# A change to a kernel

A Trainium2 kernel in raw Bass. Each change is traced through the code before it is run; then its result is given, and at the end why.

## The inputs

From the reference program:

~~~python
kernel_name = 'mk_flamingo_gated_d1_seqx_r4_05d586'
~~~

The reference program's inputs, by name, type and shape:

~~~text
x: float32 [16, 128, 256]
ctx_1024: float32 [16, 128, 256]
fside_BxS2_0: float32 [16, 128]
itok_BxS2_0_7: int32 [16, 128]
mask_BxS2_bf0: bool [16, 128]
g_xattn: float32 [1]
g_ffn: float32 [1]
L0_xattn_Wq: float32 [256, 256]
L0_xattn_Wk_b: float32 [8, 256, 256]
L0_xattn_Wv_b: float32 [8, 256, 256]
L0_xattn_Wo: float32 [256, 256]
L0_xattn_bo: float32 [256]
L0_ffn_w_router: float32 [256]
L0_ffn_W_qkv: float32 [768, 256]
L0_ffn_W_out: float32 [256, 256]
L0_ffn_g1: float32 [256]
L0_ffn_g2: float32 [256]
L0_ffn_W1: float32 [682, 256]
L0_ffn_W2: float32 [682, 256]
L0_ffn_W3: float32 [256, 682]
~~~

## The kernel

This version passes the check below. Parts that the changes do not touch are left out, as marked.

~~~python
import numpy as np
import concourse.bass as bass
from concourse import mybir
from contextlib import ExitStack
F32 = mybir.dt.float32
BF16 = mybir.dt.bfloat16
I32 = mybir.dt.int32
U32 = mybir.dt.uint32
U8 = mybir.dt.uint8
ALU = mybir.AluOpType
ACT = mybir.ActivationFunctionType
AX = mybir.AxisListType
P = 128
B = 16
D = 256
KC = D // P
H = 16
HD = D // H
G = 4
C = H // G
SLOT = P // G
E = 8
NTILE = B + E
DFF = 682
FC = 6
DFFP = FC * P
NEG = -float(2 ** 100)
SCALE = 1.0 / float(HD) ** 0.5
LN_EPS = 1e-5
RMS_EPS = 1e-6
NS = 2
NB = B // NS
UN = 4
def at_least(eng, sem, n):
    if not (isinstance(n, int) and n == 0):
        eng.wait_ge(sem, n)
def turns(eng, n, body):
    body(0)
    with eng.Fori(1, n) as i:
        body(i)
def build(nc, x, ctx_in, times, times_t, bucket_t, pad, pad_t, g_x, g_f, wq, wkv, wo, bo,
          w_router, wqkv_t, wout_t, g1, g2, w1t, w2t, w3t, out):
    stack = ExitStack()
    with stack:
        def sb(name, shape, dt=F32):
            return stack.enter_context(nc.sbuf_tensor(name, shape, dt))
        def pair(name, shape, dt=F32):
            return [sb(f"{name}{s}", shape, dt) for s in range(NS)]
        def sem(name):
            return stack.enter_context(nc.semaphore(name))
        def sems(name, n=NS):
            return [sem(f"{name}{s}") for s in range(n)]
        token_of_slot = nc.dram_tensor("token_of_slot", [NTILE * P, 1], F32, kind="Internal").ap()
        kv_sorted = nc.dram_tensor("kv_sorted", [NTILE * P, 2 * D], F32, kind="Internal").ap()
        ident = sb("ident", [P, P])
        ident_b = sb("ident_b", [P, P], BF16)
        ones_b = sb("ones_b", [P, P], BF16)
        before_b = sb("before_b", [P, P], BF16)
# ... lines 59 to 124 left out
        q_rstd = pair("q_rstd", [P, 1])
        neg_l = pair("neg_l", [P, P], BF16)
        neg_t = pair("neg_t", [P, P], BF16)
        mask_a = pair("mask_a", [P, P])
        mask_b = pair("mask_b", [P, P])
# ... lines 130 to 160 left out
        banks = [stack.enter_context(nc.psum_tensor(f"bank{i}", [P, 512], F32)) for i in range(8)]
        def bank(s, g):
            return banks[4 * s + g]
        bucket_loaded = sem("bucket_loaded")
        small_loaded = sem("small_loaded")
# ... lines 166 to 213 left out
        max_in_psum = sems("max_in_psum")
        q_aug_ready = sems("q_aug_ready")
        scores_t_ready = sems("scores_t_ready")
        probs_ready = sems("probs_ready")
# ... lines 218 to 238 left out
        def _(sp):
# ... lines 240 to 243 left out
            def load_x(s, it):
                sp.dma_start(x_sb[s][:, :], x[bass.ds(NS * it + s, 1), :, :].rearrange("a p d -> (a p) d")
                             ).then_inc(x_loaded[s], 16)
            for s in range(NS):
                load_x(s, 0)
            def store_tiles(i):
                for j in range(UN):
                    sp.wait_ge(kv_copied[j], i + 1)
                    sp.dma_start(kv_sorted[bass.ds((UN * i + j) * P, P), :], tile_kv[j][:, :]).then_inc(kv_stored[j], 16)
            turns(sp, NTILE // UN, store_tiles)
            def half(it, s, has_x, has_z, more):
                if has_z:
                    sp.wait_ge(out_ready[s], it)
                    sp.dma_start(out[bass.ds(NS * (it - 1) + s, 1), :, :].rearrange("a p d -> (a p) d"), y_out[s][:, :]
                                 ).then_inc(out_stored[s], 16)
                if has_x and more:
                    sp.wait_ge(x_bias_ready[s], it + 1)
                    sp.wait_ge(xn_ready[s], it + 1)
                    load_x(s, it + 1)
            def rows(it, first=False, last=False, more=True):
                for s in range(NS):
                    half(it, s, not last, not first, more)
            rows(0, first=True)
            with sp.Fori(1, NB - 1) as it:
                rows(it)
            rows(NB - 1, more=False)
            rows(NB, last=True)
            for s in range(NS):
                sp.wait_ge(out_stored[s], 16 * NB)
# ... lines 273 to 275 left out
        def _(pool):
# ... lines 277 to 306 left out
            pool.iota(tile_marks[:, :], pattern=[[P, B]], base=0, channel_multiplier=0,
                      allow_small_or_imprecise_dtypes=True)
            pool.iota(tile_ids[:, :], pattern=[[1, NTILE]], base=0, channel_multiplier=0,
                      allow_small_or_imprecise_dtypes=True)
            pool.tensor_copy(ident_b[:, :], ident[:, :]).then_inc(consts_ready, 1)
            pool.wait_ge(consts_ready, 1)
            pool.wait_ge(table_zeroed, 16)
# ... lines 314 to 329 left out
            def hold():
                pool.wait_ge(table_ready, 1)
            def carry(n):
                at_least(pool, pool_carried, n)
                pool.tensor_tensor(pool_held[:, :], neg_half[0:1, 0:1], neg_half[0:1, 0:1], ALU.add).then_inc(pool_carried, 1)
            def gather_tiles(i):
                hold()
                for j in range(UN):
                    at_least(pool, ctx_gathered[j], 16 * i)
                pool.tensor_copy(tile_index[:, :], table_cols[:, bass.ds(UN * i, UN)]).then_inc(index_ready, 1)
                for j in range(UN):
                    pool.wait_ge(index_ready, i + 1)
                    at_least(pool, ctx_turned[j], i)
                    carry(UN * i + j)
                    pool.indirect_dma_start(out=tile_ctx[j][:, :], out_offset=None, in_=ctx_in,
                                            in_offset=bass.IndirectOffsetOnAxis(ap=tile_index[:, j:j + 1], axis=0)
                                            ).then_inc(ctx_gathered[j], 16)
            turns(pool, NTILE // UN, gather_tiles)
            def gather_kv(s, it):
                pool.tensor_copy(kv_index[s][:, :], slot_u[:, bass.ds(NS * it + s, 1)]).then_inc(kv_index_ready[s], 1)
                pool.wait_ge(kv_index_ready[s], it + 1)
                carry(NTILE + NS * it + s)
                pool.indirect_dma_start(out=kv_raw[s][:, :], out_offset=None, in_=kv_sorted,
                                        in_offset=bass.IndirectOffsetOnAxis(ap=kv_index[s][:, 0:1], axis=0)
                                        ).then_inc(kv_gathered[s], 16)
            def spread_kv(s, it):
                pool.tensor_copy(k_pad[s][:, :, 0:HD], kv_raw[s][:, 0:D].rearrange("p (h d) -> p h d", h=H)
                                 ).then_inc(k_pad_ready[s], 1)
                pool.tensor_copy(v1[s][:, :, 0:HD], kv_raw[s][:, D:2 * D].rearrange("p (h d) -> p h d", h=H)
                                 ).then_inc(v1_ready[s], 1)
            def add_bias(s, it):
                pool.wait_ge(x_loaded[s], 16 * it + 16)
                at_least(pool, x1_ready[s], it)
                pool.tensor_tensor(x_bias[s][:, :], x_sb[s][:, :], bias_row[:, :], ALU.add).then_inc(x_bias_ready[s], 1)
            def power(s, it, k):
                if k == 0:
                    at_least(pool, h2_ready[s], it)
                pool.wait_ge(pow_asked[s], 3 * it + k + 1)
                if k == 0:
                    pool.wait_ge(kv_gathered[s], 16 * it + 16)
                    at_least(pool, k_in_psum[s], 2 * it)
                    at_least(pool, pv_ready[s], 2 * it)
                pool.tensor_tensor(pow_out[s][:, :], pow_in[s][:, :], neg_half[:, :], ALU.pow).then_inc(pow_ready[s], 1)
            for j in range(UN):
                pool.wait_ge(kv_stored[j], 16 * (NTILE // UN))
            for s in range(NS):
                gather_kv(s, 0)
            pool.wait_ge(weights_ready, 1)
            def half(it, s, has_x, y_it, more):
                if has_x:
                    power(s, it, 0)
                    spread_kv(s, it)
                    add_bias(s, it)
                    if more:
                        hold()
                        pool.wait_ge(v1_ready[s], it + 1)
                        gather_kv(s, it + 1)
                if y_it is not None:
                    power(1 - s, y_it, 2)
                if has_x:
                    power(s, it, 1)
            def rows(it, first=False, last=False, more=True):
                half(it, 0, not last, None if first else it - 1, more)
                if not last:
                    half(it, 1, True, it, more)
            rows(0, first=True)
            with pool.Fori(1, NB - 1) as it:
                rows(it)
            rows(NB - 1, more=False)
            rows(NB, last=True)
        @block.scalar
        def _(act):
            act.dma_start(gates_raw[:, 0:1], g_x.rearrange("(a n) -> a n", a=1).to_broadcast([P, 1])).then_inc(small_loaded, 16)
            act.dma_start(gates_raw[:, 1:2], g_f.rearrange("(a n) -> a n", a=1).to_broadcast([P, 1])).then_inc(small_loaded, 16)
            act.dma_start(g1_col[:, :], g1).then_inc(small_loaded, 16)
            act.dma_start(g2_col[:, :], g2).then_inc(small_loaded, 16)
            act.dma_start(time_cols[:, :], times_t).then_inc(small_loaded, 16)
            act.dma_start(pad_cols[:, :], pad_t).then_inc(small_loaded, 16)
            act.dma_start(router_row[:, :], w_router.rearrange("(a n) -> a n", a=1).to_broadcast([P, D])).then_inc(small_loaded, 16)
            act.dma_start(bias_row[:, :], bo.rearrange("(a n) -> a n", a=1).to_broadcast([P, D])).then_inc(small_loaded, 16)
            act.dma_start(time_rows[:, :], times.rearrange("(a b) t -> a (b t)", a=1).to_broadcast([P, B * P])).then_inc(rows_loaded, 16)
            act.dma_start(pad_rows[:, :], pad.rearrange("(a b) t -> a (b t)", a=1).to_broadcast([P, B * P])).then_inc(rows_loaded, 16)
            act.dma_start(raw_q[:, :, :], wq.rearrange("(k p) n -> p k n", p=P)).then_inc(weights_loaded, 16)
            act.dma_start(raw_qkv[:, :, :], wqkv_t.rearrange("(k p) n -> p k n", p=P)).then_inc(weights_loaded, 16)
            act.dma_start(w1_pad[:, :, 0:DFF], w1t.rearrange("(k p) n -> p k n", p=P)).then_inc(weights_loaded, 16)
            act.dma_start(w2_pad[:, :, 0:DFF], w2t.rearrange("(k p) n -> p k n", p=P)).then_inc(weights_loaded, 16)
            act.dma_start(w3_pad[:, 0:FC - 1, :], w3t[0:(FC - 1) * P, :].rearrange("(k p) n -> p k n", p=P)).then_inc(weights_loaded, 16)
            act.wait_ge(dve_const, 1)
            for g in range(G):
                for dst, src in ((wo_pad, wo), (wout_pad, wout_t)):
                    act.dma_start(dst[SLOT * g:SLOT * g + HD, :, :],
                                  src.rearrange("(c g j) n -> g j c n", c=C, g=G)[g]).then_inc(weights_loaded, 16)
            act.dma_start(w3_pad[0:DFF - (FC - 1) * P, FC - 1, :], w3t[(FC - 1) * P:DFF, :]).then_inc(weights_loaded, 16)
            act.wait_ge(small_loaded, 16 * 8)
            act.activation(gates[:, :], gates_raw[:, :], ACT.Tanh).then_inc(gates_ready, 1)
            def copy_tiles(i):
                for j in range(UN):
                    act.wait_ge(ctx_turned[j], i + 1)
                    act.activation(tile_ctx_t[j % 2][:, :, :], banks[j % 2][:, 0:D].rearrange("p (k m) -> p k m", k=KC),
                                   ACT.Copy).then_inc(ctx_t_ready[j], 1)
            turns(act, NTILE // UN, copy_tiles)
            def three(t):
                return t.rearrange("p (k m) -> p k m", k=KC)
            def copy_xn(s, it):
                act.wait_ge(xn_in_psum[s], it + 1)
                act.activation(xn_t[s][:, :, :], three(bank(s, 0)[:, 0:D]), ACT.Copy).then_inc(xn_t_ready[s], 1)
            def copy_q(s, u):
                act.wait_ge(q_in_psum[s], u + 1)
                act.activation(q_t[s][:, :, :], bank(s, 1)[:, :].rearrange("p (c m) -> p c m", c=C),
                               ACT.Copy).then_inc(q_t_ready[s], 1)
            def copy_k(s, u):
                act.wait_ge(k_in_psum[s], u + 1)
                act.activation(k_t[s][:, :, :], bank(s, 2)[:, :].rearrange("p (c m) -> p c m", c=C),
                               ACT.Identity, bias=minus_one_rows[:, 0:1]).then_inc(k_t_ready[s], 1)
            def copy_v(s, it):
                act.wait_ge(v_in_psum[s], it + 1)
                act.activation(v2[s][:, :, 0:HD], bank(s, 3)[:, 0:D].rearrange("p (h d) -> p h d", h=H),
                               ACT.Copy).then_inc(v2_ready[s], 1)
            def exponentials(s, u):
                act.wait_ge(scores_t_ready[s], u + 1)
                for g in range(G):
                    act.activation(probs[s][:, g, :, :], bank(s, g)[:, :].rearrange("p (c m) -> p c m", c=C),
                                   ACT.Exp, scale=SCALE).then_inc(probs_ready[s], 1)
            def copy_h(s, it):
                act.wait_ge(h_in_psum[s], it + 1)
                act.activation(h_t[s][:, :, :], three(bank(s, 3)[:, 0:D]), ACT.Copy).then_inc(h_t_ready[s], 1)
            def copy_h2(s, it):
                act.wait_ge(h2_in_psum[s], it + 1)
                act.activation(h2_t[s][:, :, :], three(bank(s, 0)[:, 0:D]), ACT.Copy).then_inc(h2_t_ready[s], 1)
            def tanh_half(s, it):
                act.wait_ge(ff_a_ready[s], it + 1)
                act.activation(tanh_a[s][:, 0:512], bank(s, 1)[:, :], ACT.Tanh, scale=0.5)
                act.activation(tanh_a[s][:, 512:DFFP], bank(s, 2)[:, 0:DFFP - 512], ACT.Tanh, scale=0.5
                               ).then_inc(tanh_ready[s], 1)
            def half(it, s, has_x, y_it):
                t = 1 - s
                if y_it is not None:
                    copy_q(t, 2 * y_it + 1)
                    copy_k(t, 2 * y_it + 1)
                if has_x:
                    copy_xn(s, it)
                if y_it is not None:
                    copy_v(t, y_it)
                if has_x:
                    copy_k(s, 2 * it)
                    copy_q(s, 2 * it)
                if y_it is not None:
                    exponentials(t, 2 * y_it + 1)
                if has_x:
                    exponentials(s, 2 * it)
                if y_it is not None:
                    copy_h2(t, y_it)
                    tanh_half(t, y_it)
                if has_x:
                    copy_h(s, it)
            def rows(it, first=False, last=False):
                half(it, 0, not last, None if first else it - 1)
                if not last:
                    half(it, 1, True, it)
            rows(0, first=True)
            with act.Fori(1, NB) as it:
                rows(it)
            rows(NB, last=True)
        @block.tensor
        def _(pe):
            pe.wait_ge(consts_ready, 1)
            pe.wait_ge(onehot_ready, 1)
            pe.matmul(banks[6][:, 0:P], before_b[:, :], onehot_b[:, :, :], start=True, stop=True)
            pe.matmul(banks[7][:, 0:P], ones_b[:, :], onehot_b[:, :, :], start=True, stop=True).then_inc(counts_ready, 1)
            pe.wait_ge(table_loaded, 16)
            pe.transpose(banks[5][:, 0:NTILE], table_rows[:, :], ident[0:NTILE, 0:NTILE]).then_inc(table_turned, 1)
            def turn(dst, src):
                for k in range(KC):
                    ins = pe.transpose(dst[:, k * P:(k + 1) * P], src[:, k * P:(k + 1) * P], ident[:, :])
                return ins
            def turn_tile(j, i):
                pe.wait_ge(ctx_gathered[j], 16 * i + 16)
                turn(banks[j % 2], tile_ctx[j]).then_inc(ctx_turned[j], 1)
            def project_tile(j, i):
                expert = nc.tensor.value_load(expert_i[0:1, bass.ds(UN * i + j, 1)], min_val=0, max_val=E - 1)
                pe.wait_ge(ctx_t_ready[j], i + 1)
                at_least(pe, kv_copied[j], i)
                for k in range(KC):
                    ins = pe.matmul(banks[2 + j][:, :], tile_ctx_t[j % 2][:, k, :],
                                    wkv_sb[:, k, bass.ds(expert, 1), :].rearrange("p a n -> p (a n)"),
                                    start=(k == 0), stop=(k == KC - 1))
                ins.then_inc(kv_in_psum[j], 1)
            pe.wait_ge(wkv_loaded, 16)
            pe.wait_ge(experts_ready, 1)
            pe.wait_ge(table_ready, 1)
            def tiles(i):
                turn_tile(0, i)
                for j in range(UN):
                    if j + 1 < UN:
                        if j + 1 >= 2:
                            pe.wait_ge(ctx_t_ready[j - 1], i + 1)
                        turn_tile(j + 1, i)
                    project_tile(j, i)
            turns(pe, NTILE // UN, tiles)
            def turn_xn(s, it):
                pe.wait_ge(xn_ready[s], it + 1)
                turn(bank(s, 0), xn[s]).then_inc(xn_in_psum[s], 1)
            def project_pad(dst, w, act_t):
                for c in range(C):
                    for k in range(KC):
                        ins = pe.matmul(dst[:, c * P:(c + 1) * P], w[:, k, c * P:(c + 1) * P], act_t[:, k, :],
                                        start=(k == 0), stop=(k == KC - 1))
                return ins
            def turn_k(s, it):
                pe.wait_ge(k_pad_ready[s], it + 1)
                for c in range(C):
                    ins = pe.transpose(bank(s, 2)[:, c * P:(c + 1) * P],
                                       k_pad[s][:, G * c:G * c + G, :].rearrange("p g w -> p (g w)"), ident[:, :])
                ins.then_inc(k_in_psum[s], 1)
            def q_layer1(s, it):
                pe.wait_ge(xn_t_ready[s], it + 1)
                project_pad(bank(s, 1), wq_pad, xn_t[s]).then_inc(q_in_psum[s], 1)
            def head(t, c, g):
                return t[SLOT * g:SLOT * g + SLOT, c, :]
            def four(m):
                return m[:, :].unsqueeze(1).to_broadcast([P, C, P])
            def scores(s, u):
                pe.wait_ge(masks_ready[s], u + 1)
                pe.wait_ge(q_t_ready[s], u + 1)
                pe.wait_ge(k_t_ready[s], u + 1)
                for g in range(G):
                    pe.matmul(bank(s, g)[:, :].rearrange("p (c m) -> p c m", c=C), ident_b[:, :], four(neg_l[s]),
                              start=True, stop=False, skip_group_check=True)
                for c in range(C):
                    for g in range(G):
                        ins = pe.matmul(bank(s, g)[:, c * P:(c + 1) * P], head(q_t[s], c, g), head(k_t[s], c, g),
                                        start=False, stop=(c == C - 1), skip_group_check=True)
                ins.then_inc(scores_ready[s], 1)
            def turn_max(s, u):
                pe.wait_ge(max_ready[s], u + 1)
                for c in range(C):
                    ins = pe.transpose(bank(s, 0)[:, c * P:(c + 1) * P],
                                       max_pad[s][:, c, :, :].rearrange("p g w -> p (g w)"), ident[:, :])
                ins.then_inc(max_in_psum[s], 1)
            def scores_turned(s, u):
                for g in (1, 2, 3, 0):
                    if g == 0:
                        pe.wait_ge(q_aug_ready[s], u + 1)
                    pe.matmul(bank(s, g)[:, :].rearrange("p (c m) -> p c m", c=C), ident_b[:, :], four(neg_t[s]),
                              start=True, stop=False, skip_group_check=True)
                for c in range(C):
                    for g in range(G):
                        ins = pe.matmul(bank(s, g)[:, c * P:(c + 1) * P], head(k_t[s], c, g), head(q_aug[s], c, g),
                                        start=False, stop=(c == C - 1), skip_group_check=True)
                ins.then_inc(scores_t_ready[s], 1)
            def weigh_values(s, u, v):
                pe.wait_ge(probs_ready[s], G * u + G)
                for c in range(C):
                    for g in range(G):
                        ins = pe.matmul(bank(s, 0)[SLOT * g:SLOT * g + SLOT, c * P:(c + 1) * P], v[s][:, G * c + g, :],
                                        probs[s][:, g, c, :], start=True, stop=True)
                ins.then_inc(pv_ready[s], 1)
            def mix_heads(s, u, w):
                pe.wait_ge(attn_t_ready[s], u + 1)
                for c in range(C):
                    ins = pe.matmul(bank(s, 2)[:, 0:D], attn_t[s][:, c, :], w[:, c, :], start=(c == 0), stop=(c == C - 1))
                ins.then_inc(mixed_ready[s], 1)
            def turn_score(s, it):
                pe.wait_ge(score_ready[s], it + 1)
                pe.transpose(bank(s, 0)[:, 0:P], score_wide[s][:, :], ident[:, :]).then_inc(score_in_psum[s], 1)
            def turn_h(s, it):
                pe.wait_ge(h_ready[s], it + 1)
                turn(bank(s, 3), h[s]).then_inc(h_in_psum[s], 1)
            def q_and_k_layer2(s, it):
                pe.wait_ge(h_t_ready[s], it + 1)
                project_pad(bank(s, 1), wq2_pad, h_t[s]).then_inc(q_in_psum[s], 1)
                project_pad(bank(s, 2), wk2_pad, h_t[s]).then_inc(k_in_psum[s], 1)
            def v_layer2(s, it):
                for k in range(KC):
                    ins = pe.matmul(bank(s, 3)[:, 0:D], h_t[s][:, k, :], wv2[:, k, :], start=(k == 0), stop=(k == KC - 1))
                ins.then_inc(v_in_psum[s], 1)
            def turn_h2(s, it):
                pe.wait_ge(h2_ready[s], it + 1)
                turn(bank(s, 0), h2[s]).then_inc(h2_in_psum[s], 1)
            def ff_place(s, n, first, second):
                return (bank(s, first)[:, n * P:(n + 1) * P] if n < 4 else bank(s, second)[:, (n - 4) * P:(n - 3) * P])
            def ff_up(s, w, first, second, chunks, done=None):
                for n in chunks:
                    for k in range(KC):
                        ins = pe.matmul(ff_place(s, n, first, second), w[:, k, n * P:(n + 1) * P], h2_t[s][:, k, :],
                                        start=(k == 0), stop=(k == KC - 1))
                if done is not None:
                    ins.then_inc(done[s], 1)
            def ff_down(s, it, chunks):
                pe.wait_ge(hidden_ready[s], it + 1)
                for n in chunks:
                    ins = pe.matmul(bank(s, 3)[:, 0:D], hidden[s][:, n * P:(n + 1) * P], w3_pad[:, n, :],
                                    start=(n == 0), stop=(n == FC - 1), skip_group_check=True)
                if chunks[-1] == FC - 1:
                    ins.then_inc(ff_ready[s], 1)
            pe.wait_ge(weights_ready, 1)
            pe.wait_ge(consts_ready, 1 + 2 * NS)
            def half(it, s, has_x, y_it, has_z):
                t = 1 - s
                has_y = y_it is not None
                if has_y:
                    q_and_k_layer2(t, y_it)
                if has_x:
                    if has_z:
                        pe.wait_ge(hidden_ready[s], it)
                    turn_xn(s, it)
                    turn_k(s, it)
                if has_y:
                    v_layer2(t, y_it)
                if has_x:
                    q_layer1(s, it)
                if has_y:
                    pe.wait_ge(v2_ready[t], y_it + 1)
                    scores(t, 2 * y_it + 1)
                if has_x:
                    scores(s, 2 * it)
                if has_y:
                    turn_max(t, 2 * y_it + 1)
                    scores_turned(t, 2 * y_it + 1)
                if has_x:
                    turn_max(s, 2 * it)
                    scores_turned(s, 2 * it)
                if has_y:
                    weigh_values(t, 2 * y_it + 1, v2)
                if has_x:
                    pe.wait_ge(v1_ready[s], it + 1)
                    weigh_values(s, 2 * it, v1)
                if has_y:
                    mix_heads(t, 2 * y_it + 1, wout_pad)
                if has_z:
                    ff_down(s, it - 1, range(4))
                if has_x:
                    mix_heads(s, 2 * it, wo_pad)
                if has_y:
                    turn_h2(t, y_it)
                if has_z:
                    ff_down(s, it - 1, range(4, FC))
                if has_y:
                    pe.wait_ge(h2_t_ready[t], y_it + 1)
                    ff_up(t, w1_pad, 1, 2, range(FC), ff_a_ready)
                    ff_up(t, w2_pad, 3, 0, range(4))
                if has_x:
                    turn_h(s, it)
                    turn_score(s, it)
                if has_y:
                    ff_up(t, w2_pad, 3, 0, range(4, FC), ff_b_ready)
            def rows(it, first=False, last=False):
                half(it, 0, not last, None if first else it - 1, not first)
                if not last:
                    half(it, 1, True, it, not first)
            rows(0, first=True)
            with pe.Fori(1, NB) as it:
                rows(it)
            rows(NB, last=True)
            ff_down(1, NB - 1, range(FC))
        @block.vector
        def _(dve):
            dve.memset(wo_pad[:, :, :], 0.0)
            dve.memset(wout_pad[:, :, :], 0.0)
            dve.memset(w3_pad[:, FC - 1, :], 0.0).then_inc(dve_const, 1)
            dve.wait_ge(bucket_loaded, 16)
            for e in range(E):
                ins = dve.tensor_scalar(onehot[:, e, :], bucket_i[:, :], float(e), None, ALU.is_equal)
            ins.then_inc(route, 1)
            dve.wait_ge(route, 1)
            dve.tensor_copy(onehot_b[:, :, :], onehot[:, :, :]).then_inc(onehot_ready, 1)
            dve.wait_ge(consts_ready, 1)
            dve.wait_ge(counts_ready, 1)
            flat = "p e b -> p (e b)"
            dve.tensor_tensor_scan(totals_scan[:, :, :].rearrange(flat), scan_keep[:, :, :].rearrange(flat),
                                   banks[7][:, 0:P], 0.0, ALU.mult, ALU.add).then_inc(route, 1)
            dve.wait_ge(route, 2)
            dve.tensor_tensor(over[:, :, :], totals_scan[:, :, B - 1:B].to_broadcast([P, E, B]),
                              tile_marks[:, :].unsqueeze(1).to_broadcast([P, E, B]), ALU.is_gt).then_inc(route, 1)
            dve.tensor_tensor(rank[:, :, :].rearrange(flat), totals_scan[:, :, :].rearrange(flat), banks[7][:, 0:P],
                              ALU.subtract).then_inc(route, 1)
            dve.wait_ge(route, 4)
            dve.tensor_tensor(rank[:, :, :].rearrange(flat), rank[:, :, :].rearrange(flat), banks[6][:, 0:P],
                              ALU.add).then_inc(route, 1)
            dve.tensor_reduce(tiles_e[:, :], over[:, :, :], AX.X, ALU.add).then_inc(route, 1)
            dve.wait_ge(route, 6)
            dve.tensor_tensor_scan(tiles_end[:, :], ones_e[:, :], tiles_e[:, :], 0.0, ALU.mult, ALU.add).then_inc(route, 1)
            dve.wait_ge(route, 7)
            dve.tensor_tensor(tiles_base[:, :], tiles_end[:, :], tiles_e[:, :], ALU.subtract).then_inc(route, 1)
            dve.tensor_tensor(past[:, :, :], tiles_end[0:1, :].unsqueeze(1).to_broadcast([1, NTILE, E]),
                              tile_ids[0:1, :].unsqueeze(2).to_broadcast([1, NTILE, E]), ALU.is_le).then_inc(route, 1)
            dve.wait_ge(route, 9)
            dve.scalar_tensor_tensor(rank[:, :, :], tiles_base[:, :].unsqueeze(2).to_broadcast([P, E, B]), float(P),
                                     rank[:, :, :], ALU.mult, ALU.add).then_inc(route, 1)
            dve.tensor_reduce(expert_f[:, :], past[:, :, :], AX.X, ALU.add).then_inc(route, 1)
            dve.wait_ge(route, 11)
            dve.tensor_tensor(rank[:, :, :], rank[:, :, :], onehot[:, :, :], ALU.mult).then_inc(route, 1)
            dve.tensor_scalar(expert_i[:, :], expert_f[:, :], float(E - 1), None, ALU.min).then_inc(experts_ready, 1)
            dve.wait_ge(route, 12)
            dve.tensor_reduce(slot_f[:, :], rank[:, :, :].rearrange("p e b -> p b e"), AX.X, ALU.add).then_inc(route, 1)
            dve.wait_ge(route, 13)
            dve.tensor_copy(slot_u[:, :], slot_f[:, :]).then_inc(slots_ready, 1)
            for t in (wq_pad, wq2_pad, wk2_pad):
                dve.memset(t[:, :, :], 0.0)
            for t in (w1_pad, w2_pad):
                ins = dve.memset(t[:, :, DFF:DFFP], 0.0)
            ins.then_inc(dve_const, 1)
            dve.wait_ge(dve_const, 2)
            dve.wait_ge(weights_loaded, 16 * (6 + 2 * G))
            dve.wait_ge(small_loaded, 16 * 8)
            def padded(t, k):
                return t[:, k, :].rearrange("p (h w) -> p h w", h=H)[:, :, 0:HD]
            def heads(t):
                return t.rearrange("p (h d) -> p h d", h=H)
            for k in range(KC):
                dve.tensor_copy(padded(wq_pad, k), heads(raw_q[:, k, :]))
                dve.tensor_scalar(padded(wq2_pad, k), heads(raw_qkv[:, k, 0:D]), g1_col[:, k:k + 1], None, ALU.mult)
                dve.tensor_scalar(padded(wk2_pad, k), heads(raw_qkv[:, k, D:2 * D]), g1_col[:, k:k + 1], None, ALU.mult)
                dve.tensor_scalar(wv2[:, k, :], raw_qkv[:, k, 2 * D:3 * D], g1_col[:, k:k + 1], None, ALU.mult)
                dve.tensor_scalar(w1_pad[:, k, 0:DFF], w1_pad[:, k, 0:DFF], g2_col[:, k:k + 1], None, ALU.mult)
                dve.tensor_scalar(w2_pad[:, k, 0:DFF], w2_pad[:, k, 0:DFF], g2_col[:, k:k + 1], None, ALU.mult)
            dve.wait_ge(rows_loaded, 32)
            dve.tensor_scalar(open_rows[:, :], pad_rows[:, :], -NEG, NEG, ALU.mult, ALU.add)
            dve.tensor_scalar(open_cols[:, :], pad_cols[:, :], -NEG, NEG, ALU.mult, ALU.add)
            dve.wait_ge(gates_ready, 1)
            dve.tensor_scalar(bias_row[:, :], bias_row[:, :], gates[:, 0:1], None, ALU.mult).then_inc(weights_ready, 1)
            dve.wait_ge(weights_ready, 1)
            dve.wait_ge(table_turned, 1)
            dve.tensor_copy(table_cols[:, :], banks[5][:, 0:NTILE]).then_inc(table_ready, 1)
            def copy_tiles(i):
                for j in range(UN):
                    dve.wait_ge(kv_in_psum[j], i + 1)
                    at_least(dve, kv_stored[j], 16 * i)
                    dve.tensor_copy(tile_kv[j][:, :], banks[2 + j][:, :]).then_inc(kv_copied[j], 1)
            turns(dve, NTILE // UN, copy_tiles)
            X_STEPS, Y_STEPS, Z_STEPS = 15, 8, 2
            ROW_STEPS = X_STEPS + Y_STEPS + Z_STEPS
            base, count = [0] * NS, [0] * NS
            def step(s, ins):
                count[s] += 1
                ins.then_inc(dve_step[s], 1)
            def last_step(s):
                dve.wait_ge(dve_step[s], base[s] + count[s])
            def moments(s, src):
                step(s, dve.bn_stats(stats[s][:, :], src))
                last_step(s)
                dve.memset(dve_held[:, :], 0.0)
                step(s, dve.bn_aggr(mean_var[s][:, :], stats[s][:, :]))
                last_step(s)
                step(s, dve.tensor_scalar(pow_in[s][:, 0:1], mean_var[s][:, 1:2], LN_EPS, None, ALU.add))
                last_step(s)
                dve.scalar_tensor_tensor(pow_in[s][:, 1:2], pow_in[s][:, 0:1], RMS_EPS, mean_var[s][:, 1:2],
                                         ALU.mult, ALU.add).then_inc(pow_asked[s], 1)
            def time_masks(s, it):
                b = NS * it + s
                t_row = time_rows[:, bass.ds(b * P, P)]
                t_col = time_cols[:, bass.ds(b, 1)]
                step(s, dve.scalar_tensor_tensor(neg_l[s][:, :], t_row, t_col, open_rows[:, bass.ds(b * P, P)],
                                                 ALU.is_le, ALU.mult))
                dve.tensor_scalar(neg_t[s][:, :], t_row, t_col, open_cols[:, bass.ds(b, 1)], ALU.is_ge, ALU.mult
                                  ).then_inc(masks_ready[s], 1)
                last_step(s)
                step(s, dve.tensor_reduce(any_open[s][:, :], neg_l[s][:, :], AX.X, ALU.max))
            def normalise_x(s, it):
                dve.wait_ge(pow_ready[s], 3 * it + 1)
                last_step(s)
                step(s, dve.scalar_tensor_tensor(q_rstd[s][:, :], any_open[s][:, :], 0.0, pow_out[s][:, 0:1],
                                                 ALU.is_equal, ALU.mult))
                last_step(s)
                dve.tensor_scalar(xn[s][:, :], x_sb[s][:, :], mean_var[s][:, 0:1], q_rstd[s][:, 0:1],
                                  ALU.subtract, ALU.mult).then_inc(xn_ready[s], 1)
            def maxima(s, u):
                dve.wait_ge(scores_ready[s], u + 1)
                for g in range(G):
                    ins = dve.tensor_reduce(max_pad[s][:, :, g, HD], bank(s, g)[:, :].rearrange("p (c m) -> p c m", c=C),
                                            AX.X, ALU.max)
                ins.then_inc(max_ready[s], 1)
            def join_max(s, u):
                dve.wait_ge(max_in_psum[s], u + 1)
                dve.tensor_tensor(q_aug[s][:, :, :], bank(s, 0)[:, :].rearrange("p (c m) -> p c m", c=C), q_t[s][:, :, :],
                                  ALU.add).then_inc(q_aug_ready[s], 1)
            def divide(s, u):
                dve.wait_ge(pv_ready[s], u + 1)
                step(s, dve.transpose(mixed_blocks[s][:, :, :].rearrange("p h w -> p (h w)"), bank(s, 0)[:, :]))
                last_step(s)
                step(s, dve.reciprocal(denom[s][:, :].unsqueeze(2), mixed_blocks[s][:, :, HD:HD + 1]))
                last_step(s)
                step(s, dve.tensor_tensor(attn_blocks[s][:, :, 0:HD], mixed_blocks[s][:, :, 0:HD],
                                          denom[s][:, :].unsqueeze(2).to_broadcast([P, H, HD]), ALU.mult))
                last_step(s)
                dve.transpose(attn_t[s][:, :, :].rearrange("p c m -> p (c m)"),
                              attn_blocks[s][:, :, :].rearrange("p h w -> p (h w)")).then_inc(attn_t_ready[s], 1)
            def residual1(s, it):
                dve.wait_ge(mixed_ready[s], 2 * it + 1)
                dve.wait_ge(x_bias_ready[s], it + 1)
                at_least(dve, out_ready[s], it)
                step(s, dve.scalar_tensor_tensor(x1[s][:, :], bank(s, 2)[:, 0:D], gates[:, 0:1], x_bias[s][:, :],
                                                 ALU.mult, ALU.add))
                last_step(s)
                dve.memset(dve_held[:, :], 0.0).then_inc(x1_ready[s], 1)
            def normalise_x1(s, it):
                dve.wait_ge(pow_ready[s], 3 * it + 2)
                step(s, dve.tensor_scalar(y[s][:, :], x1[s][:, :], mean_var[s][:, 0:1], pow_out[s][:, 0:1],
                                          ALU.subtract, ALU.mult))
                dve.tensor_scalar(h[s][:, :], x1[s][:, :], mean_var[s][:, 0:1], pow_out[s][:, 1:2],
                                  ALU.subtract, ALU.mult).then_inc(h_ready[s], 1)
                last_step(s)
                step(s, dve.tensor_tensor_reduce(junk[s][:, :], y[s][:, :], router_row[:, :], 1.0, 0.0, ALU.mult,
                                                 ALU.add, score[s][:, 0:1]))
                last_step(s)
                dve.tensor_copy(score_wide[s][:, :], score[s][:, 0:1].to_broadcast([P, P])).then_inc(score_ready[s], 1)
            def rank_masks(s, it):
                dve.wait_ge(score_in_psum[s], it + 1)
                row, col = bank(s, 0)[:, 0:P], score[s][:, 0:1]
                dve.scalar_tensor_tensor(mask_a[s][:, :], row, col, later_neg[:, :], ALU.is_le, ALU.mult)
                step(s, dve.tensor_scalar(mask_b[s][:, :], row, col, NEG, ALU.is_lt, ALU.mult))
                last_step(s)
                step(s, dve.tensor_tensor(neg_l[s][:, :], mask_a[s][:, :], mask_b[s][:, :], ALU.min))
                last_step(s)
                dve.scalar_tensor_tensor(mask_a[s][:, :], row, col, earlier_neg[:, :], ALU.is_ge, ALU.mult)
                step(s, dve.tensor_scalar(mask_b[s][:, :], row, col, NEG, ALU.is_gt, ALU.mult))
                last_step(s)
                dve.tensor_tensor(neg_t[s][:, :], mask_a[s][:, :], mask_b[s][:, :], ALU.min).then_inc(masks_ready[s], 1)
            def residual2(s, it):
                dve.wait_ge(mixed_ready[s], 2 * it + 2)
                step(s, dve.tensor_tensor(x2[s][:, :], bank(s, 2)[:, 0:D], y[s][:, :], ALU.add))
                last_step(s)
                step(s, dve.tensor_tensor_reduce(junk[s][:, :], x2[s][:, :], x2[s][:, :], 1.0 / D, 0.0, ALU.mult,
                                                 ALU.add, score[s][:, 0:1]))
                last_step(s)
                dve.tensor_scalar(pow_in[s][:, :], score[s][:, 0:1].to_broadcast([P, 2]), RMS_EPS, None, ALU.add
                                  ).then_inc(pow_asked[s], 1)
            def normalise_x2(s, it):
                dve.wait_ge(pow_ready[s], 3 * it + 3)
                dve.tensor_scalar(h2[s][:, :], x2[s][:, :], pow_out[s][:, 0:1], None, ALU.mult).then_inc(h2_ready[s], 1)
            def swiglu(s, it):
                dve.wait_ge(tanh_ready[s], it + 1)
                dve.scalar_tensor_tensor(silu_a[s][:, 0:512], tanh_a[s][:, 0:512], 1.0, bank(s, 1)[:, :], ALU.add, ALU.mult)
                step(s, dve.scalar_tensor_tensor(silu_a[s][:, 512:DFFP], tanh_a[s][:, 512:DFFP], 1.0,
                                                 bank(s, 2)[:, 0:DFFP - 512], ALU.add, ALU.mult))
                dve.wait_ge(ff_b_ready[s], it + 1)
                last_step(s)
                dve.scalar_tensor_tensor(hidden[s][:, 0:512], bank(s, 3)[:, :], 0.5, silu_a[s][:, 0:512], ALU.mult, ALU.mult)
                dve.scalar_tensor_tensor(hidden[s][:, 512:DFFP], bank(s, 0)[:, 0:DFFP - 512], 0.5, silu_a[s][:, 512:DFFP],
                                         ALU.mult, ALU.mult).then_inc(hidden_ready[s], 1)
            def residual3(s, it):
                dve.wait_ge(ff_ready[s], it + 1)
                step(s, dve.tensor_tensor(x3[s][:, :], bank(s, 3)[:, 0:D], x2[s][:, :], ALU.add))
                at_least(dve, out_stored[s], 16 * it)
                last_step(s)
                dve.scalar_tensor_tensor(y_out[s][:, :], x3[s][:, :], gates[:, 1:2], x1[s][:, :], ALU.mult, ALU.add
                                         ).then_inc(out_ready[s], 1)
            dve.wait_ge(consts_ready, 1 + 2 * NS)
            def half(it, s, has_x, y_it, has_z):
# ... lines 879 to 903 left out
                if has_x:
                    residual1(s, it)
                    moments(s, x1[s][:, :])
                    normalise_x1(s, it)
            def rows(it, first=False, last=False):
                count[:] = [0, 0]
                if not first:
                    base[0], base[1] = ROW_STEPS * it - Z_STEPS, ROW_STEPS * it - Y_STEPS - Z_STEPS
                half(it, 0, not last, None if first else it - 1, not first)
                if not last:
                    half(it, 1, True, it, not first)
                    assert count[0] == ROW_STEPS - Z_STEPS * first, count
                    assert count[1] == (X_STEPS if first else ROW_STEPS), count
            rows(0, first=True)
            with dve.Fori(1, NB) as it:
                rows(it)
            rows(NB, last=True)
            swiglu(1, NB - 1)
            residual3(1, NB - 1)
_ORDER = ["x", "ctx", "times", "times_t", "bucket_t", "pad", "pad_t", "g_x", "g_f", "wq", "wkv", "wo", "bo",
          "w_router", "wqkv_t", "wout_t", "g1", "g2", "w1t", "w2t", "w3t"]
def kernel(x, ctx_1024, fside_BxS2_0, itok_BxS2_0_7, mask_BxS2_bf0, g_xattn, g_ffn, L0_xattn_Wq, L0_xattn_Wk_b,
# ... lines 926 to 941 left out
    }
    nc = bacc.Bacc("TRN2", target_bir_lowering=False, num_devices=1)
    arrays, args = {}, []
    for name in _ORDER:
        arrays[f"in_{name}"] = data[name]
        args.append(nc.dram_tensor(f"in_{name}", data[name].shape, mybir.dt.from_np(data[name].dtype),
                                   kind="ExternalInput").ap())
    args.append(nc.dram_tensor("out_0", (B, P, D), F32, kind="ExternalOutput").ap())
    build(nc, *args)
    r = run_bass_kernel_spmd(nc, [arrays], core_ids=[0])
    return r.results[0]["out_0"]
~~~

## The check

Each version is built for the chip and then run in the instruction-level simulator with its race detector on. The run must end, and the outputs must be finite and agree with the reference within bounds. A version can fail by a data race, a semaphore race, a deadlock, NaN or inf, wrong values, a read of memory that it has not written, or a refusal by the build. The simulator fills memory that was never written with NaN and refuses most reads of bytes that still belong to an earlier tile.

## Change 1, to the kernel above

~~~diff
--- before.py
+++ after.py
@@ -546,19 +546,19 @@
                 project_pad(bank(s, 1), wq_pad, xn_t[s]).then_inc(q_in_psum[s], 1)
             def head(t, c, g):
                 return t[SLOT * g:SLOT * g + SLOT, c, :]
-            def four(m):
-                return m[:, :].unsqueeze(1).to_broadcast([P, C, P])
+            def add_mask(s, c, g, mask):
+                pe.matmul(bank(s, g)[:, c * P:(c + 1) * P], ident_b[:, :], mask[:, :], start=True, stop=False,
+                          skip_group_check=True)
             def scores(s, u):
                 pe.wait_ge(masks_ready[s], u + 1)
                 pe.wait_ge(q_t_ready[s], u + 1)
                 pe.wait_ge(k_t_ready[s], u + 1)
-                for g in range(G):
-                    pe.matmul(bank(s, g)[:, :].rearrange("p (c m) -> p c m", c=C), ident_b[:, :], four(neg_l[s]),
-                              start=True, stop=False, skip_group_check=True)
                 for c in range(C):
                     for g in range(G):
+                        add_mask(s, c, g, neg_l[s])
+                    for g in range(G):
                         ins = pe.matmul(bank(s, g)[:, c * P:(c + 1) * P], head(q_t[s], c, g), head(k_t[s], c, g),
-                                        start=False, stop=(c == C - 1), skip_group_check=True)
+                                        start=False, stop=True, skip_group_check=True)
                 ins.then_inc(scores_ready[s], 1)
             def turn_max(s, u):
                 pe.wait_ge(max_ready[s], u + 1)
@@ -567,15 +567,15 @@
                                        max_pad[s][:, c, :, :].rearrange("p g w -> p (g w)"), ident[:, :])
                 ins.then_inc(max_in_psum[s], 1)
             def scores_turned(s, u):
-                for g in (1, 2, 3, 0):
-                    if g == 0:
-                        pe.wait_ge(q_aug_ready[s], u + 1)
-                    pe.matmul(bank(s, g)[:, :].rearrange("p (c m) -> p c m", c=C), ident_b[:, :], four(neg_t[s]),
-                              start=True, stop=False, skip_group_check=True)
+                for g in range(1, G):
+                    add_mask(s, 0, g, neg_t[s])
+                pe.wait_ge(q_aug_ready[s], u + 1)
                 for c in range(C):
+                    for g in (range(1) if c == 0 else range(G)):
+                        add_mask(s, c, g, neg_t[s])
                     for g in range(G):
                         ins = pe.matmul(bank(s, g)[:, c * P:(c + 1) * P], head(k_t[s], c, g), head(q_aug[s], c, g),
-                                        start=False, stop=(c == C - 1), skip_group_check=True)
+                                        start=False, stop=True, skip_group_check=True)
                 ins.then_inc(scores_t_ready[s], 1)
             def weigh_values(s, u, v):
                 pe.wait_ge(probs_ready[s], G * u + G)
~~~

### Trace

1. Hunk by hunk.
   - Hunk 1 removes `four` and adds `add_mask(s, c, g, mask)`: one matmul of `ident_b` with a `[P, P]` mask into columns `c*P:(c+1)*P` of `bank(s, g)`, with `start=True`.
   - Still in hunk 1, `scores` drops the four whole-bank mask matmuls. Each c now issues four `add_mask` calls on `neg_l[s]`, then four head matmuls with `stop=True`.
   - Hunk 2 changes `scores_turned`: masks for c=0, g=1..3 come before `q_aug_ready`. After it come the c=0, g=0 mask and the c=0 heads, then four masks and four heads for each c=1..3, on `neg_t[s]`. No semaphore, buffer or wait is added or removed.

2. Names and operand legality. Is `four` still used anywhere? The tensor block is printed in full, and its only callers were the two replaced matmuls.
   - `ident_b[:, :]` is `[128,128]` BF16 and `neg_l`, `neg_t` are `[P, P]` BF16, so contraction is 128 and the output is 128 partitions by 128 fp32 columns, 512 bytes of one 2048-byte bank. The largest start is 3*128=384, ending at 512 exactly.
   - `ident_b` is written by Pool before `consts_ready`, which PE waits for at its start. The masks are covered by `masks_ready[s]`, which `scores` waits for at u+1 before any `add_mask`. On DVE, `neg_l` is completed through `last_step(s)`, either before the increment's chain ends or by the preceding steps.
   - In `time_masks` the increment rides on `neg_t`, with `neg_l` issued just before it and not waited for. Does that expose `neg_l` more? The first new read is c=0, g=0, right after the same waits as the old first read, so the protection has not moved. VectorE is a strict FIFO queue, and the `neg_l` write precedes the incrementing instruction on it.

3. The written-bits are the main question. The Trainium skill's PSUM page says a start matmul clears the bits of the whole 2 KiB bank on the quadrants written, not just its own columns, and leaves the data. Does the mask for c=1 damage c=0? Bank(s,0) in `scores`, by hand:
   - c=0: the mask clears all bits, writes columns 0..127 and sets their bits. Head (0,0) finds them set and adds, so columns 0..127 hold mask plus score.
   - c=1: the mask clears all bits, including those of 0..127, whose data stays. It writes 128..255 and sets those bits; head (1,0) adds there only.
   - c=3: the mask writes 384..511, then head (3,0) adds. Nothing later in `scores` touches 0..383.
   
   Only one group is open per bank at a time, because the head for (c,g) is issued before the mask for (c+1,g) and PE matmuls complete in program order. The four groups open between the mask loop and the head loop are in four different banks. Had the masks of all c come first, before the heads, partial sums would have been overwritten; the loop nesting excludes that.

4. The same test for `scores_turned`, where the peeled loop could miss or repeat a mask. Order: masks (0,1), (0,2), (0,3); the wait; then c=0 takes `range(1)`, so mask (0,0); heads (0,0)..(0,3). c=1 takes `range(G)`: masks (1,0)..(1,3), heads; c=2 and c=3 alike. Each of 16 blocks gets exactly one mask, before its head. Old bits left by the max transposes in bank 0 are cleared by mask (0,0).

5. Bank hazards against other engines. Is any bank written earlier than before?
   - In `scores`, the first write still follows all three waits, and for layer 2 the `v2_ready` wait that frees bank 3. Later writes come later than before.
   - In `scores_turned`, banks 1..3 were read by `maxima`. `turn_max` waits `max_ready[s]` at u+1, incremented by the last of DVE's four reductions. Bank 0 is read by `join_max`, whose instruction increments `q_aug_ready`; mask (0,0) stands after that wait. Columns 128..511 of bank 0 are written later still.
   - Readers afterwards wait `scores_ready` or `scores_t_ready`, attached to head (3,3), the last matmul issued. The tensor page states that matmuls complete in order, so every mask and head has landed.

6. Two TensorE writes into one bank. The PSUM page warns that different row tiles may not write the same bank at once. Head (c,g) uses rows 32g..32g+31 and always goes to bank g, so concurrent heads go to distinct banks. New adjacency: head (c,3) is followed by mask (c+1,0) into bank 0, to which head (c,0) wrote three matmuls earlier. Could both be in flight?
   - The mask occupies all four row groups, including row group 0, so it is not a disjoint row tile able to run beside that head. It also starts later in program order.
   - The tightest pair is mask (c+1,3) into bank 3, four matmuls after head (c,3). The measured collision concerns different row tiles of one tiling mode; the full-height mask is not one of those. The Trainium skill does not say explicitly how a full-height matmul beside a row tile behaves, so a small doubt stays here.

7. Mask lifetime. The masks are read until c=3 now. Could DVE overwrite `neg_l` or `neg_t` earlier? `rank_masks` waits `score_in_psum`, incremented by `turn_score`, which PE issues after `scores` and `scores_turned` of layer 1. The next row's `time_masks` placement in DVE `half` is left out. However, the old whole-bank reads also preceded the increments on head (3,3), and no PE increment lies between an old mask place and its new place. Any semaphore order that covered the old reads also covers the new ones.

8. Deadlock. PE's waits are the same, in the same order, with the same values: `masks_ready`, `q_t_ready`, `k_t_ready`, then `max_ready`, then `q_aug_ready`. The matmuls ahead of `q_aug_ready` need nothing from DVE beyond what the old ones needed. Increment counts per call stay one.

9. Values and flags. Each element still receives mask first, then score, in fp32, so the sum is the same. `stop=True` on every head only ends a group that is truly finished, and the last-flag has no effect on hardware. `skip_group_check=True` is on both. `project_pad` already builds four successive start groups in one bank, consistent with the bit rule used in step 3.

10. Weighing. The riskiest new access is `add_mask` for c≥1, clearing the bits of a bank that holds finished columns. It is closed by the nesting `for c in range(C):` around both inner loops, which finishes block c before block c+1 starts. No fault was found; the forecast is a pass, with slight doubt over step 6.

Verdict before the run: it passes the check (chance of passing: 94 in 100).

### Result

The version passed the check.

## Why change 1 passed

A near version produced NaN or inf:

~~~text
NonfiniteError: dt.float32@bank1_set:[[512, 128], [1, 512]]_acted has 128 nonfinite elements, 0.1953125%
~~~

From that version to this one:

~~~diff
--- before.py
+++ after.py
@@ -568,10 +568,9 @@
                 ins.then_inc(max_in_psum[s], 1)
             def scores_turned(s, u):
-                for c in range(2):
-                    for g in range(1, G):
-                        add_mask(s, c, g, neg_t[s])
+                for g in range(1, G):
+                    add_mask(s, 0, g, neg_t[s])
                 pe.wait_ge(q_aug_ready[s], u + 1)
                 for c in range(C):
-                    for g in (range(1) if c < 2 else range(G)):
+                    for g in (range(1) if c == 0 else range(G)):
                         add_mask(s, c, g, neg_t[s])
                     for g in range(G):
~~~

The risk is in the written-bits. The Trainium skill's PSUM page states that a start matmul clears the bits of the whole 2 KiB bank on the quadrants it writes and leaves the data, and that a later matmul without start overwrites where the bit is clear. `add_mask` uses `start=True` on one 128-column block of a bank holding four. It is sound because `for c in range(C):` issues head (c,g) before mask (c+1,g), so a cleared block already holds its finished sum. Ahead of `q_aug_ready` only `add_mask(s, 0, g, neg_t[s])` runs, one mask per bank.

The near version issues masks for c=0 and c=1 there, for banks 1 to 3. Mask (1,g) clears the bits of columns 0..127, so head (0,g) overwrites the mask instead of adding to it. `q_aug` still carries the row maximum. Where every key is masked that maximum is near `NEG`; with the mask lost, the difference is hugely positive and `ACT.Exp` gives inf. The message names `bank1_set…_acted` with 128 nonfinite elements of 65536, which likely is one query column over 128 partitions in set 0. Bank 0 is spared, since its mask (c,0) still stands directly before the heads of c. The all-masked query is likely; the message does not name it.

The trace in hindsight. Step 3 decided it, with step 4 for the peeled loop. Step 6 is false in two counts. "head (c,0) wrote three matmuls earlier": mask (c+1,0) comes four matmuls after head (c,0), as does every mask (c+1,g) after its head. "The tightest pair is mask (c+1,3)": mask (0,0) in `scores_turned` is immediately followed by head (0,0) into the same bank, one matmul apart. The replaced code had that same adjacency. Step 2's claim that `neg_l` is completed through `last_step(s)` does not hold in `time_masks`, where `last_step(s)` comes after the increment of `masks_ready`; the next bullet of that step says that `neg_l` is not waited for. Step 7's remark on the next `time_masks` touches the left-out part of `half`, but its argument rests on printed increments. The result settles the order and values in the simulator; step 6's doubt about a full-height matmul beside a row tile on the chip stays open, not run.

To carry over. When one whole-bank start matmul is split into several per-column-block start matmuls, check that every accumulation into a block is issued before the next start in that bank and quadrant, including in any blocks hoisted ahead of a wait.
